# A change to a kernel

A Trainium2 kernel in raw Bass. Each change is traced through the code before it is run; then its result is given, and at the end why.

## The inputs

The reference program's inputs, by name, type and shape:

~~~text
L0_attn_x: float32 [2, 1024, 128]
L0_attn_Wq: float32 [128, 128]
L0_attn_Wk: float32 [128, 128]
L0_attn_Wv: float32 [128, 128]
L0_attn_Wo: float32 [128, 128]
L0_attn_W_down_kv: float32 [128, 32]
L0_attn_W_up_k: float32 [32, 128]
L0_attn_W_up_v: float32 [32, 128]
L0_ffn_router_w: float32 [160, 128]
L0_ffn_expert_bias: float32 [160]
L0_ffn_w_gate: float32 [160, 64, 128]
L0_ffn_w_down: float32 [160, 128, 64]
L0_ffn_w_gate_shared: float32 [64, 128]
L0_ffn_w_down_shared: float32 [128, 64]
L1_attn_M_init: float32 [128, 128]
L1_attn_eta_w: float32 [128]
L1_attn_eta_b: float32 [1]
L1_attn_alpha_w: float32 [128]
L1_attn_alpha_b: float32 [1]
L1_attn_gate_w: float32 [128]
L1_attn_gate_b: float32 [1]
L1_attn_vg_w1: float32 [128, 128]
L1_attn_vg_w2: float32 [128, 128]
L1_ffn_gate_w: float32 [8, 128]
L1_ffn_w13_weight: float32 [8, 512, 128]
L1_ffn_w2_weight: float32 [8, 128, 256]
~~~

## The kernel

This version passes the check below. Parts that the changes do not touch are left out, as marked.

~~~python
from contextlib import ExitStack
import concourse.bass as bass
import numpy as np
from concourse import mybir
F32 = mybir.dt.float32
BF16 = mybir.dt.bfloat16
F32R = mybir.dt.float32r
I32 = mybir.dt.int32
ALU = mybir.AluOpType
ACT = mybir.ActivationFunctionType
AX = mybir.AxisListType
P = 128
B, S, D = 2, 1024, 128
T = B * S
NT = T // P
G = 4
GW = T // G
TPG = NT // G
H, HD = 16, 8
NH = B * H
QT = S // P
LAT = 32
PAIRS = 9
CLAMP = 10000.0
DECAY = 0.01 * 0.01
SCALE = 1.0 / (float(np.sqrt(np.float32(D))) + 1e-8)
EPS = 1e-5
NE, EI, TOPK = 160, 64, 8
MT_N = NE * EI // P
ROUTED = 2.5
NCHUNK = 4
CE = NE // NCHUNK
PAIRS_C = CE // 2
CH = 64
NCH = S // CH
MAX_LR, MIN_DECAY, MAX_NORM, NORM_EPS = 0.2, 0.5, 30.0, 1e-5
NE2, FI2 = 8, 256
FT_N = NE2 * FI2 // P
RING = 8
BOUND = 40.0
TW = 2 * S - P
CREDIT = 2
class Link:
    def __init__(self, eng, sem):
        self.eng, self.sem, self.n, self.turn = eng, sem, 0, 0
    def sign(self, ins):
        ins.then_inc(self.sem, 1)
        self.n += 1
        return ins
    def wait(self):
        self.eng.wait_ge(self.sem, self.n + self.turn)
    def __call__(self, ins):
        self.sign(ins)
        self.wait()
        return ins
    def end_loop(self, turns, per_turn):
        self.n, self.turn = self.n + (turns - 1) * per_turn, 0
def build(nc, a, out):
    with ExitStack() as ctx:
        def sb(name, shape, dt=F32):
            return ctx.enter_context(nc.sbuf_tensor(name, shape, dt))
        def sem(name):
            return ctx.enter_context(nc.semaphore(name))
        def dram(name, shape, dt):
            return nc.dram_tensor(name, shape, dt, kind="Internal").ap()
        bank01 = ctx.enter_context(nc.psum_tensor("bank01", [P, 1024], F32))
        bank23 = ctx.enter_context(nc.psum_tensor("bank23", [P, 1024], F32))
        bank45 = ctx.enter_context(nc.psum_tensor("bank45", [P, 1024], F32))
        bank67 = ctx.enter_context(nc.psum_tensor("bank67", [P, 1024], F32))
        wide = [bank01, bank23, bank45, bank67]
        def bank(n):
            return wide[n // 2][:, (n % 2) * 512:(n % 2) * 512 + 512]
        x = sb("x", [P, NT, D])
        xn = sb("xn", [P, NT, D])
        xnT = sb("xnT", [P, T])
# ... lines 76 to 125 left out
        rest = [ring[:, (5 + u) * S:(5 + u) * S + TPG * NE].rearrange("p (t e) -> p t e", t=TPG) for u in range(2)]
# ... lines 127 to 130 left out
        c_tok_parts = [t.rearrange("p t (e i) -> p t e i", i=3) for t in c_tok]
# ... lines 132 to 149 left out
        vg2T = sb("vg2T", [P, D])
        ones = sb("ones", [P, P])
        root = sb("root", [P, NT])
        state = [sb(f"state{b}", [P, 2 * D]) for b in range(B)]
# ... lines 154 to 158 left out
        by_half = sb("by_half", [P, NT, 2])
        x_mean = sb("x_mean", [P, B * NCH])
        k_mean = sb("k_mean", [P, B * NCH])
        by_chunk = sb("by_chunk", [P, 4, B * NCH])
        first_half_ones = sb("first_half_ones", [P, P])
        steps = sb("steps", [P, NCH, B, 3])
        steps_flat = steps[:, :, :, :].rearrange("p n b c -> p (n b c)")
        step = [sb(f"step{u}", [P, B * 3]) for u in range(2)]
        silu_z = [sb(f"silu_z{b}", [P, CH]) for b in range(B)]
        h_sum = [sb(f"h_sum{b}", [P, 1]) for b in range(B)]
        m_sq = sb("m_sq", [P, B, D])
        m_norm = sb("m_norm", [P, 4, B])
        out_sum = [sb(f"out_sum{b}", [P, CH]) for b in range(B)]
        memT = big[:, 3 * T:4 * T]
        def across(ap, n):
            return bass.AP(ap.tensor, ap.offset, [list(ap.ap[0]), [0, n]])
        w_gate2 = sb("w_gate2", [P, NE2])
        r_max = sb("r_max", [P, NT])
        r_sum = sb("r_sum", [P, NT])
        soft = sb("soft", [P, NT, NE2])
        padded = ring[:, 4 * S + 0:4 * S + 512].rearrange("p (k t e) -> p k t e", k=2, t=NT)
        best = ring[:, 4 * S + 512:4 * S + 768].rearrange("p (k t e) -> p k t e", k=2, t=NT)
# ... lines 181 to 194 left out
        dve_link = sem("dve_link")
# ... lines 196 to 286 left out
        fold_psum = sem("fold_psum")
        fold_ready = sem("fold_ready")
        step_ready = sem("step_ready")
        state_ready = [sem(f"state_ready{b}") for b in range(B)]
        mz_psum = [sem(f"mz_psum{b}") for b in range(B)]
        mz_silu = [sem(f"mz_silu{b}") for b in range(B)]
        err_psum = [sem(f"err_psum{b}") for b in range(B)]
        old_psum = [sem(f"old_psum{b}") for b in range(B)]
        scale_ready = sem("scale_ready")
        out_copied = [sem(f"out_copied{b}") for b in range(B)]
        tok_sums = sem("tok_sums")
        out_psum = [sem(f"out_psum{b}") for b in range(B)]
        out_taken = [sem(f"out_taken{b}") for b in range(B)]
        rows_ready = sem("rows_ready")
        norm_psum = sem("norm_psum")
        norm_sq = sem("norm_sq")
        norm_ready = sem("norm_ready")
        mem_psum = sem("mem_psum")
        w1_loaded = sem("w1_loaded")
# ... lines 306 to 311 left out
        combine_ready = sem("combine_ready")
        xl_ready = sem("xl_ready")
        spread_ready = sem("spread_ready")
        c_cast = sem("c_cast")
        c_left = sem("c_left")
        c_psum = sem("c_psum")
# ... lines 318 to 329 left out
        acc_done = sem("acc_done")
        accT_ready = sem("accT_ready")
        acc_psum = sem("acc_psum")
        def x_dram(t):
            return t.rearrange("b (t p) d -> p (b t) d", p=P)
        def ready(eng, s, n):
            eng.wait_ge(s, n + (1 + CREDIT))
        def free(eng, s, n, buffers=2):
            eng.wait_ge(s, n + (1 + CREDIT - buffers))
        def logits1(g):
            return wide[2 + g % 2][:].rearrange("p (b e) -> p b e", b=2)[:, :, 0:2 * NE]
        block = ctx.enter_context(nc.Block())
        @block.sync
        def _(sp):
            for g in range(G):
                ts = slice(g * TPG, (g + 1) * TPG)
                sp.dma_start(x[:, ts, :], x_dram(a["x"])[:, ts, :]).then_inc(x_loaded, 16)
            for dst, src in ((wq[:], "wq"), (wk[:], "wk"), (wv[:], "wv"), (wo[:], "wo"), (w_down[:], "w_down"),
                             (w_up[:, 0:D], "w_up_k"), (w_up[:, D:2 * D], "w_up_v")):
                sp.dma_start(dst, a[src]).then_inc(w_loaded, 16)
            for dst, src in ((w_router[:], a["w_router"]), (w_shared[:], a["w_shared"]), (wd_shared[:], a["wd_shared"]),
                             (b_router[:], bass.AP(a["b_router"].tensor, 0, [[0, P], [1, NE]]))):
                sp.dma_start(dst, src).then_inc(w1_loaded, 16)
            sp.dma_start(b_tok[:], bass.AP(a["b_tok"].tensor, 0, [[0, P], [1, 3]])).then_inc(w2_loaded, 16)
            for dst, src in ((w_tok[:], "w_tok"), (m0[:], "m0"), (state[0][:, 0:D], "m0T"),
                             (state[1][:, 0:D], "m0T"), (vg1T[:], "vg1T"), (vg2[:], "vg2"), (vg2T[:], "vg2T")):
                sp.dma_start(dst, a[src]).then_inc(w2_loaded, 16)
            sp.dma_start(w_gate2[:], a["w_gate2"]).then_inc(w3_loaded, 16)
            def load_weights(name, m, u, loaded):
                w = a[name]
                sp.dma_start(w_raw[u][:, 0:w.shape[2]], w[bass.ds(m, 1), :, :].rearrange("m p n -> p (m n)")).then_inc(loaded[u], 16)
            for u in range(2):
                load_weights("w_exp", u, u, exp_loaded)
            def load_stacks(n, u):
                for v in range(2):
                    sp.dma_start(q_stack[v][u][0:PAIRS * HD, :], bass.AP(q_dram[v].tensor, n * (5 * HD * S),
                                                                         [[HD * S, 3], [S, 3 * HD], [1, S]]))\
                        .then_inc(stacks_loaded[u], 16)
                    sp.dma_start(k_stack[v][u][0:PAIRS * HD, :], bass.AP(k_dram[v].tensor, n * (3 * HD * S),
                                                                         [[0, 3], [S, 3 * HD], [1, S]]))\
                        .then_inc(stacks_loaded[u], 16)
# ... lines 371 to 417 left out
        def _(pool):
# ... lines 419 to 431 left out
            def norm(k):
                for g in range(G):
                    ts = slice(g * TPG, (g + 1) * TPG)
                    pool.wait_ge(var_ready, G * k + g + 1)
                    link(pool.tensor_scalar(rstd[:, ts], mv[:, ts, 1], EPS, None, ALU.add))
                    pool.tensor_tensor(rstd[:, ts], rstd[:, ts], half[:, ts], ALU.pow).then_inc(rstd_ready, 1)
# ... lines 438 to 450 left out
            link.sign(pool.memset(ring[:, 6 * S:8 * S], 0.0))
            link.wait()
            pool.sem_inc(stacks_zero, 1)
            pool.wait_ge(table, 5)
# ... lines 455 to 471 left out
            def take_values(n, u):
                pool.tensor_copy(v_cur[u][:, :, 0:HD], v_flat[:, bass.ds(n * (QT * HD), QT * HD)].rearrange("p (t d) -> p t d", t=QT))\
                    .then_inc(v_loaded, 1)
# ... lines 475 to 498 left out
            def split_weights(u, width, done):
                raw = w_raw[u][:, 0:width]
                link(pool.tensor_tensor(wh[u][:, 0:width], raw, across(ones[:, 0:1], width), ALU.mult))
                pool.tensor_tensor(wl[u][:, 0:width], w_raw[u][:, 0:width], wh[u][:, 0:width].bitcast(F32), ALU.subtract)\
                    .then_inc(done, 1)
# ... lines 504 to 531 left out
            for t in (hh, hl):
                for u in range(2):
                    link.sign(pool.tensor_copy(t[u][:], ring[:, 0:GW]))
            link.wait()
            pool.sem_inc(ffn_zero, 1)
            pool.wait_ge(steps_ready, 1)
            pool.sem_inc(step_ready, CREDIT)
            pool.sem_inc(norm_ready, CREDIT)
            with pool.Fori(0, NCH // 2) as i:
                for u in range(2):
# ... lines 542 to 546 left out
                    ready(pool, norm_sq, n)
                    pool.tensor_tensor(m_norm[:, 2, :], m_norm[:, 1, :], root[:, 0:B], ALU.pow).then_inc(norm_ready, 1)
            norm(3)
            pool.wait_ge(ffn_loaded[0], 16)
# ... lines 551 to 564 left out
        def _(act):
# ... lines 566 to 572 left out
            def norm(k):
                for g in range(G):
                    n = G * k + g
                    act.wait_ge(xnT_psum, n + 1)
                    cols = slice(g * GW, (g + 1) * GW)
                    if k % 2:
                        act.activation(xh[:, cols], bank(n % 2), ACT.Copy)
                    act.activation(xnT[:, cols], bank(n % 2), ACT.Copy).then_inc(xnT_ready, 1)
                    if k == 2:
                        act.wait_ge(xn_ready, n + 1)
                        act.activation(squares[:, cols], xn[:, g * TPG:(g + 1) * TPG, :].rearrange("p t d -> p (t d)"), ACT.Square)\
                            .then_inc(squares_ready, 1)
            def cast(g, i):
                if g >= 2 and i == 0:
                    act.wait_ge(parts_saved[g % 2], 16 * 16)
                for w in range(2):
                    act.wait_ge(folded_ready, 6 * g + 2 * i + w + 1)
                    act.activation(parts[g % 2][:, 2 + w, i, :], folded[:, 2 + w, :], ACT.Copy).then_inc(part_cast, 1)
            norm(0)
            for g in range(G):
                act.wait_ge(kv_psum, g + 1)
                act.activation(kvT, bank(3), ACT.Copy).then_inc(kv_ready, 1)
                act.wait_ge(q_psum, g + 1)
                if g >= 2:
                    act.wait_ge(parts_ready, g - 1)
                    act.wait_ge(folded_ready, 6 * (g - 1))
                act.activation(qk_f[g % 2][:, 0, :], bank(2), ACT.Copy, scale=SCALE).then_inc(q_ready, 1)
                if g:
                    cast(g - 1, 0)
                act.wait_ge(lat_psum, g + 1)
                act.activation(latT, bank(4)[0:LAT, :], ACT.Copy).then_inc(lat_ready, 1)
                act.wait_ge(k_psum, g + 1)
                act.activation(qk_f[g % 2][:, 1, :], bank(5), ACT.Copy).then_inc(k_ready, 1)
                if g:
                    cast(g - 1, 1)
# ... lines 608 to 636 left out
            with act.Else():
                act.sem_inc(exp_ready, CREDIT)
                act.sem_inc(prT_ready, CREDIT)
                with act.Fori(0, NH // 2) as i:
                    for c in range(2 * QT + 1):
# ... lines 642 to 648 left out
                        if c >= 1:
                            n = i * (2 * QT) + (c - 1)
                            ready(act, prT_psum, n)
                            free(act, o_psum, n)
                            act.activation(prT[(c - 1) % 2], wide[2][:], ACT.Copy).then_inc(prT_ready, 1)
            for g in range(G):
                act.wait_ge(oT_psum, g + 1)
                act.activation(oT[:, g * GW:(g + 1) * GW], bank(g % 2), ACT.Copy).then_inc(oT_ready, 1)
            norm(1)
            for g in range(G):
                ts = slice(g * TPG, (g + 1) * TPG)
                act.wait_ge(logit_ready, g + 1)
                act.activation(gates[:, ts, :], gates[:, ts, :], ACT.Sigmoid).then_inc(gate_ready, 1)
            for g in range(G):
                act.wait_ge(shared_psum, g + 1)
                if g >= 2:
                    act.wait_ge(shared_down, g - 1)
                if g < 2:
                    act.wait_ge(moe_zero, 1)
                act.activation(act_out[g % 2][0:EI], bank(4 + g % 2)[0:EI, :], ACT.Silu).then_inc(shared_act, 1)
            for g in range(G + 1):
                if g >= 1:
                    for k in range(NCHUNK):
                        act.wait_ge(c_psum, g)
                        act.activation(c_rows[0:3 * CE, k * T + (g - 1) * GW:k * T + g * GW],
                                       bank(4 + k).bitcast(BF16)[0:3 * CE, 0:GW], ACT.Copy).then_inc(c_ready, 1)
                if g < G:
                    r = rest[g % 2][:, :, :]
                    for i in range(3):
                        act.wait_ge(combine_ready if i == 0 else c_left, g + 1 if i == 0 else 2 * g + i)
                        act.activation(c_tok_parts[g % 2][:, :, :, i], r, ACT.Copy).then_inc(c_cast, 1)
            act.sem_inc(silu_ready, CREDIT)
            act.sem_inc(hh_ready, CREDIT - 1)
            def high_part(n, c, weighted, done, split):
                ready(act, weighted, n - 1)
                act.wait_ge(done, n + CREDIT)
                act.activation(hh[(c - 1) % 2][:], hid[(c - 1) % 2], ACT.Copy).then_inc(split, 1)
            with act.Fori(0, MT_N // 2) as i:
                for c in range(2 * G):
                    n = i * (2 * G) + c
                    ready(act, z_psum, n)
                    free(act, hid_ready, n)
                    act.activation(act_out[c % 2], bank(4 + c % 2), ACT.Silu).then_inc(silu_ready, 1)
                    high_part(n, c, hid_ready, down_done, hh_ready)
            high_part(MT_N * G, 0, hid_ready, down_done, hh_ready)
            for g in range(G):
                act.wait_ge(acc_done, 1)
                act.activation(accT[:, g * GW:(g + 1) * GW], bank(g), ACT.Copy).then_inc(accT_ready, 1)
            act.wait_ge(fold_psum, 1)
            link(act.activation(vg2_cat[:, 0:D], vg2T[:], ACT.Copy, scale=1.0 / CH))
            act.activation(vg2_cat[:, D:2 * D], bank(2)[:, 0:D], ACT.Copy, scale=1.0 / CH).then_inc(fold_ready, 1)
            for b in range(B):
                act.activation(state[b][:, D:2 * D], bank(2)[:, D:2 * D], ACT.Copy).then_inc(fold_ready, 1)
            norm(2)
            act.wait_ge(tok_psum, 1)
            for k in range(2):
                act.activation(tok[:, :, k], bank(3)[:, 0:2 * NT].rearrange("p (t k) -> p t k", k=2)[:, :, k], ACT.Sigmoid,
                               bias=b_tok[:, k:k + 1]).then_inc(tok_ready, 1)
            act.wait_ge(gate_psum, 1)
            act.activation(by_chunk[:, 0, :], bank(5)[:, 0:B * NCH], ACT.Sigmoid, bias=b_tok[:, 2:3]).then_inc(gate_row, 1)
            for b in range(B):
                act.sem_inc(mz_silu[b], CREDIT)
                act.sem_inc(out_copied[b], CREDIT)
            with act.Fori(0, NCH // 2) as i:
                for u in range(2):
                    n = i * 2 + u
                    ready(act, scale_ready, n)
                    for b in range(B):
                        ready(act, mz_psum[b], n)
                        act.activation(silu_z[b][:], bank(b)[:, 0:CH], ACT.Silu, scale=m_norm[:, 3, b:b + 1],
                                       accum_out=h_sum[b][:]).then_inc(mz_silu[b], 1)
                    for b in range(B):
                        ready(act, out_taken[b], n)
                        act.activation(memT[:, bass.ds(i * (2 * CH) + (b * S + u * CH), CH)], out_sum[b][:],
                                       ACT.Copy).then_inc(out_copied[b], 1)
            norm(3)
            act.wait_ge(shifted, 1)
            act.activation(soft[:], soft[:], ACT.Exp).then_inc(exp2_ready, 1)
            act.wait_ge(c2T_psum, 1)
            act.activation(c2_rows[0:3 * NE2, :], wide[2][:].bitcast(BF16)[0:3 * NE2, :], ACT.Copy).then_inc(c2T_ready, 1)
            act.sem_inc(silu2_ready, CREDIT)
            act.sem_inc(hh2_ready, CREDIT - 1)
            with act.Fori(0, NE2) as i:
                for c in range(2 * G):
# ... lines 733 to 738 left out
            for g in range(G):
                act.wait_ge(acc2_done, 1)
                act.activation(accT[:, g * GW:(g + 1) * GW], bank(g), ACT.Copy).then_inc(accT2_ready, 1)
        @block.tensor
        def _(pe):
            pe.wait_ge(consts, 1)
            def norm(k):
                for g in range(G):
                    n = G * k + g
                    pe.wait_ge(xn_ready, n + 1)
                    if g >= 2:
                        pe.wait_ge(xnT_ready, n - 1)
                    for t in range(TPG):
                        ins = pe.transpose(bank(n % 2)[:, t * P:(t + 1) * P], xn[:, g * TPG + t, :], ident[:])
                    ins.then_inc(xnT_psum, 1)
            def squares_of(g):
                if g == 0:
                    pe.wait_ge(stacks_zero, 1)
                for w in range(2):
                    pe.wait_ge(qk_sq_ready, 2 * g + w + 1)
                    if g:
                        pe.wait_ge(sq_taken, 2 * (g - 1) + w + 1)
                    pe.matmul(bank(7 * w)[0:H, :], head_ones[:], qk_sq[:, w, :], start=True, stop=True).then_inc(sq_psum, 1)
            norm(0)
            pe.wait_ge(w_loaded, 7 * 16)
            for g in range(G):
# ... lines 765 to 768 left out
                pe.matmul(bank(3), wk[:], cols, start=True, stop=False)
                pe.matmul(bank(3), wv[:], cols, start=False, stop=True).then_inc(kv_psum, 1)
                if g:
                    pe.wait_ge(q_ready, g)
# ... lines 773 to 831 left out
                def turn(n, u, half_):
                    if half_ == 0:
                        ready(pe, evac_ready, n)
                        free(pe, head_ready, n)
                    for t in range(2 * half_, 2 * half_ + 2):
                        ins = pe.transpose(bank(6 + u)[:, t * P:(t + 1) * P], evac[1 - u][:, t * P:(t + 1) * P], ident[:])
                    if half_ == 1:
                        ins.then_inc(evacT_psum, 1)
                def body(i, last):
                    for c in range(2 * QT):
                        if not last or c + 2 < 2 * QT:
                            scores(i, c + 2)
                        if c % 2:
                            products(i, c)
                        if c % QT in (2, 4):
                            turn(i * 2 + c // QT, c // QT, c % QT // 2 - 1)
# ... lines 848 to 903 left out
            def shared_sum(g):
                pe.wait_ge(shared_act, g + 1)
                pe.matmul(bank(g), wd_shared[:], act_out[g % 2][0:EI], start=True, stop=False, skip_group_check=True)\
                    .then_inc(shared_down, 1)
# ... lines 908 to 917 left out
            for g in range(G):
                if g >= 2:
                    pe.wait_ge(shared_act, g - 1)
                if g == 0:
                    pe.wait_ge(logit_ready, G)
                pe.matmul(bank(4 + g % 2)[0:EI, :], w_shared[:], xnT[:, g * GW:(g + 1) * GW], start=True, stop=True)\
                    .then_inc(shared_psum, 1)
                if g:
                    shared_sum(g - 1)
            shared_sum(G - 1)
            for g in range(G):
                pe.wait_ge(c_cast, 3 * (g + 1))
                if g == 0:
                    pe.wait_ge(shared_act, G)
                    pe.wait_ge(logit_ready, G)
                if g:
                    pe.wait_ge(c_ready, NCHUNK * g)
                for t in range(TPG):
                    for k in range(NCHUNK):
                        ins = pe.transpose(bank(4 + k).bitcast(BF16)[0:3 * CE, t * P:(t + 1) * P],
                                           c_tok[g % 2][:, t, k * 3 * CE:(k + 1) * 3 * CE], ident_b[:])
                ins.then_inc(c_psum, 1)
            pe.wait_ge(moe_zero, 1)
            pe.wait_ge(spread_ready, 1)
# ... lines 942 to 945 left out
            def three(out_, w, x_, stop, start=True):
                for k, (i, j) in enumerate(((0, 0), (1, 0), (0, 1))):
                    ins = pe.matmul(out_, w[i], x_[j], start=start and k == 0, stop=stop and k == 2,
                                    skip_group_check=not start)
                return ins
            def down_low(s_, at, n, ready_low):
                pe.wait_ge(ready_low, n + 4)
                return pe.matmul(bank(s_ % G), wh[s_ // G % 2][:, at:at + D], hl[s_ % 2][:], start=False, stop=False,
                                 skip_group_check=True)
            def down_high(s_, at, n, ready_high):
                ready(pe, ready_high, n)
                for w in (wh, wl):
                    ins = pe.matmul(bank(s_ % G), w[s_ // G % 2][:, at:at + D], hh[s_ % 2][:], start=False, stop=False,
                                    skip_group_check=True)
                return ins
            with pe.Fori(0, NCHUNK) as j:
                with pe.Fori(0, PAIRS_C // 2) as i:
                    for c in range(2 * G):
# ... lines 964 to 972 left out
                        pe.matmul(bank(6 + c % 2), spread[0:3 * CE, bass.ds(i * (2 * P) + u * P, P)],
                                  c_rows[0:3 * CE, bass.ds(j * T + g * GW, GW)], start=True, stop=True).then_inc(cb_psum, 1)
                        down_high((c - 2) % (2 * G), D, n - 2, hh_ready).then_inc(down_done, 1)
            for c in range(2):
# ... lines 977 to 1002 left out
            pe.wait_ge(km_ready, 1)
            pe.matmul(bank(5)[:, 0:B * NCH], across(w_tok[:, 2:3], P), k_mean[:], start=True, stop=True).then_inc(gate_psum, 1)
            pe.wait_ge(steps_ready, 1)
            pe.wait_ge(fold_ready, 1 + B)
# ... lines 1007 to 1012 left out
            with pe.Fori(0, NCH // 2) as i:
                for u in range(2):
                    n = i * 2 + u
                    chunk = [xnT[:, bass.ds(i * (2 * CH) + (b * S + u * CH), CH)] for b in range(B)]
                    for b in range(B):
                        free(pe, state_ready[b], n, 1)
                        pe.matmul(bank(b)[:, 0:CH], state[b][:, D:2 * D], chunk[b], start=True, stop=True).then_inc(mz_psum[b], 1)
                    free(pe, rows_ready, n, 1)
                    pe.matmul(bank(6)[:, 256:256 + B], ones[:], m_norm[:, 0, :], start=True, stop=True).then_inc(norm_psum, 1)
                    ready(pe, step_ready, n)
                    for b in range(B):
                        pe.matmul(bank(2 + b)[:, 0:2 * D], across(step[u][:, 3 * b + 2:3 * b + 3], P), state[b][:],
                                  start=True, stop=True).then_inc(old_psum[b], 1)
                    for b in range(B):
                        free(pe, out_taken[b], n, 1)
                        pe.matmul(bank(4 + b)[:, 0:CH], state[b][:, 0:D], chunk[b], start=True, stop=True)
                    for b in range(B):
                        ready(pe, mz_silu[b], n)
                        pe.matmul(bank(6 + b)[:, 0:2 * D], across(h_sum[b][:], P), vg2_cat[:], start=True, stop=True)\
                            .then_inc(err_psum[b], 1)
                    for b in range(B):
                        pe.matmul(bank(4 + b)[:, CH:2 * CH], vg2T[:], silu_z[b][:], start=True, stop=True).then_inc(out_psum[b], 1)
            for b in range(B):
                ready(pe, out_copied[b], NCH - 1)
            for g in range(G):
                for t in range(TPG):
                    ins = pe.transpose(bank(g)[:, t * P:(t + 1) * P], memT[:, g * GW + t * P:g * GW + (t + 1) * P], ident[:])
                ins.then_inc(mem_psum, 1)
            norm(3)
            pe.wait_ge(w3_loaded, 16)
            for t in range(NT):
                pe.wait_ge(xnT_ready, 3 * G + t // TPG + 1)
                ins = pe.matmul(bank(4)[:, t * NE2:(t + 1) * NE2], xnT[:, t * P:(t + 1) * P], w_gate2[:], start=True, stop=True)
            ins.then_inc(logit2_psum, 1)
            pe.wait_ge(c2_split, 1)
# ... lines 1048 to 1057 left out
            with pe.Fori(0, NE2) as i:
                for c in range(2 * G):
# ... lines 1060 to 1068 left out
                    free(pe, hid2_ready, n, 1)
                    pe.matmul(bank(6), spread2[:, bass.ds(i * P, P)], c2_rows[:, cols], start=True, stop=True).then_inc(c2_psum, 1)
                    down_high((c - 2) % (2 * G), 2 * D, n - 2, hh2_ready).then_inc(down2_done, 1)
            for c in range(2):
# ... lines 1073 to 1081 left out
        def _(dve):
            link = Link(dve, dve_link)
            def norm(k):
                for g in range(G + 1):
                    if g < G:
                        tiles = range(g * TPG, (g + 1) * TPG)
                        if k == 0:
                            dve.wait_ge(x_loaded, 16 * G)
                        else:
                            dve.wait_ge(x_ready, G * (k - 1) + g + 1)
                        for t in tiles:
                            link.sign(dve.bn_stats(stats[:, t, :], x[:, t, :]))
                        link.wait()
                        for t in tiles:
                            ins = dve.bn_aggr(mv[:, t, :], stats[:, t, :])
                            if t < tiles[-1]:
                                link.sign(ins)
                        link.wait()
                        ins.then_inc(var_ready, 1)
                    if g >= 1:
                        tiles = range((g - 1) * TPG, g * TPG)
                        dve.wait_ge(rstd_ready, G * k + g)
                        for t in tiles:
                            ins = dve.tensor_scalar(xn[:, t, :], x[:, t, :], mv[:, t, 0:1], rstd[:, t:t + 1], ALU.subtract, ALU.mult)
                            if t < tiles[-1]:
                                link.sign(ins)
                        link.wait()
                        ins.then_inc(xn_ready, 1)
                    if k % 2 and g >= 2:
                        low_x(k, g - 2)
                if k % 2:
                    for g in range(G - 1, G):
                        low_x(k, g)
            def low_x(k, g):
                cols = slice(g * GW, (g + 1) * GW)
                dve.wait_ge(xnT_ready, G * k + g + 1)
                dve.tensor_tensor(xl[:, cols], xnT[:, cols], xh[:, cols].bitcast(F32), ALU.subtract).then_inc(xl_ready, 1)
            link(dve.memset(evac[0][:], 0.0))
            for t, width in ((hh, GW), (hl, GW), (wh, 3 * D), (wl, 3 * D)):
# ... lines 1121 to 1123 left out
            def largest_squares(g):
                for w in range(2):
                    dve.wait_ge(sq_psum, 2 * g + w + 1)
                    dve.tensor_reduce(sq_max[:, w * G + g:w * G + g + 1], bank(7 * w)[0:H, :], AX.X, ALU.max).then_inc(sq_taken, 1)
            dve.wait_ge(table, 5)
            for g in range(G):
# ... lines 1130 to 1135 left out
                for w in range(2):
                    link.sign(dve.tensor_tensor(folded[:, w, :], qk_f[g % 2][:, 0, :], fold[:, w, o:o + GW], ALU.mult))
                link.wait()
                for i in range(3):
                    for w in range(2):
                        ins = dve.tensor_copy(parts[g % 2][:, w, i, :], folded[:, w, :])
                        if i < 2 or w == 0:
                            link.sign(ins)
                    link.wait()
                    if i < 2:
                        for w in range(2):
                            link.sign(dve.tensor_tensor(folded[:, w, :], folded[:, w, :], parts[g % 2][:, w, i, :], ALU.subtract))
                        link.wait()
                ins.then_inc(parts_ready, 1)
                if g:
# ... lines 1151 to 1157 left out
            link(dve.tensor_reduce(bound[0:1, 6:7], bank(5)[0:1, 0:H], AX.X, ALU.max))
            dve.scalar_tensor_tensor(bound[0:1, 0:1], bound[0:1, 5:6], 0.0, bound[0:1, 6:7], ALU.mult, ALU.add).then_inc(bound_sq, 1)
            dve.wait_ge(bound_psum, 3)
            link(dve.tensor_scalar(minus_bound[:], bank(4)[:, 0:1], -1.0, None, ALU.mult))
# ... lines 1162 to 1164 left out
            link(dve.tensor_tensor(corner[:], decay[:, diagonal], corner[:], ALU.mult))
            dve.tensor_scalar(flag[:], bound[0:1, 1:2], BOUND, None, ALU.is_le).then_inc(flag_ready, 1)
            dve.wait_ge(flag_ready, 1)
            fast = dve.value_load(flag[0:1, 0:1], min_val=0, max_val=1)
            with dve.If(fast == 1):
# ... lines 1170 to 1173 left out
                def diagonal_tile(i, c):
                    n, k = i * (2 * QT) + c, c % QT
                    ready(dve, first_half, n)
                    tile = wide[c % 2][:, k * P:(k + 1) * P]
                    dve.tensor_tensor(tile, tile, corner[:], ALU.mult).then_inc(corner_done, 1)
                def evacuate(i, c):
                    u = c // QT
                    n = i * 2 + u
                    dve.wait_ge(pv_done, i * (2 * QT) + (c + RING))
                    free(dve, evacT_psum, n)
                    dve.tensor_copy(evac[1 - u][:], bank(4 + 1 - u)).then_inc(evac_ready, 1)
                def finish(n, u, part):
# ... lines 1186 to 1190 left out
                    elif part == 1:
                        flink.wait()
                        flink.sign(dve.reciprocal(o_inv[:, u, :].rearrange("p (t h) -> p t h", t=4), o_sum[u][:, :, :, HD]))
                    else:
                        flink.wait()
                        for h in range(2):
                            inv = o_inv[:, u, h:QT:2]
# ... lines 1198 to 1200 left out
                            if h == 0:
                                flink.sign(ins)
                        flink.wait()
                        ins.then_inc(head_ready, 1)
                def body(i, last):
                    for c in range(2 * QT):
                        if not last or c + 2 < 2 * QT:
                            diagonal_tile(i, c + 2)
                        if c % QT == 0:
                            evacuate(i, c)
                        if c % QT >= 5:
                            finish(i * 2 + c // QT, c // QT, c % QT - 5)
# ... lines 1213 to 1225 left out
            with dve.Else():
# ... lines 1227 to 1230 left out
                with dve.Fori(0, NH // 2) as i:
                    per_turn = 2 * QT * 4
                    slink.turn = i * per_turn
                    for c in range(2 * QT + 2):
                        if c < 2 * QT:
# ... lines 1236 to 1243 left out
                            slink(dve.tensor_reduce(row[:, c % 2, 0:1], sc[c % 2], AX.X, ALU.max))
                            dve.tensor_scalar(row[:, c % 2, 1:2], row[:, c % 2, 0:1], -1.0, None, ALU.mult).then_inc(max_ready, 1)
                        if c >= 2:
                            n, u, q = i * (2 * QT) + (c - 2), (c - 2) // QT, (c - 2) % QT
# ... lines 1248 to 1250 left out
                            dve.tensor_scalar(o_heads[:, q, :, :].rearrange("p n d -> p (n d)")[:, bass.ds((i * 2 + (u + 1)) * HD, HD)], bank(6 + c % 2)[:, 0:HD],
                                              row[:, c % 2, 3:4], None, ALU.mult).then_inc(o_ready, 1)
                    assert slink.n == per_turn
                ready(dve, o_ready, NH * QT - 1)
                dve.sem_inc(o_all, 1)
            for g in range(G):
                ts = slice(g * TPG, (g + 1) * TPG)
                dve.wait_ge(y_psum, g + 1)
                dve.tensor_tensor(x[:, ts, :], x[:, ts, :], bank(2 + g % 2).rearrange("p (t d) -> p t d", t=TPG), ALU.add)\
                    .then_inc(x_ready, 1)
            norm(1)
            dve.wait_ge(w1_loaded, 4 * 16)
            def leave(g, i):
                r = rest[g % 2][:, :, :]
                dve.wait_ge(c_cast, 3 * g + i + 1)
                dve.tensor_tensor(r, r, c_tok_parts[g % 2][:, :, :, i], ALU.subtract).then_inc(c_left, 1)
            bias4 = bass.AP(b_router[:].tensor, b_router[:].offset, [list(b_router[:].ap[0]), [0, 2], [0, 2], [1, NE]])
            for g in range(G):
                dve.wait_ge(logit_psum, g + 1)
                v = gates[:, g * TPG:(g + 1) * TPG, :].rearrange("p (b t) e -> p b t e", b=2)
                dve.tensor_tensor(v, logits1(g).rearrange("p b (t e) -> p b t e", t=2), bias4, ALU.add).then_inc(logit_ready, 1)
            for g in range(G):
                tiles = range(g * TPG, (g + 1) * TPG)
                ts = slice(g * TPG, (g + 1) * TPG)
                dve.wait_ge(gate_ready, g + 1)
                for t in tiles:
                    link.sign(dve.max(top[:, t, :], gates[:, t, :]))
                link.wait()
                if g >= 2:
                    dve.wait_ge(c_cast, 3 * (g - 1))
                left = rest[g % 2]
                for t in tiles:
                    link.sign(dve.match_replace(left[:, t % TPG, :], top[:, t, :], gates[:, t, :], -1.0))
                if g:
                    leave(g - 1, 0)
                link(dve.tensor_reduce(top_sum[:, ts], top[:, ts, :], AX.X, ALU.add))
                link(dve.tensor_scalar(top_sum[:, ts], top_sum[:, ts], 1e-9, None, ALU.add))
                link(dve.reciprocal(top_inv[:, ts], top_sum[:, ts]))
                link(dve.tensor_scalar(top_inv[:, ts], top_inv[:, ts], -ROUTED, None, ALU.mult))
                link(dve.scalar_tensor_tensor(left[:, :, :], left[:, :, :], 0.0, gates[:, ts, :], ALU.max, ALU.subtract))
                inv = top_inv[:, ts]
                dve.tensor_tensor(left[:, :, :], left[:, :, :], bass.AP(inv.tensor, inv.offset, [list(inv.ap[0]), list(inv.ap[1]), [0, NE]]),
                                  ALU.mult).then_inc(combine_ready, 1)
                if g:
                    leave(g - 1, 1)
# ... lines 1296 to 1299 left out
            def low_part(n, c, high_ready, done, split):
                ready(dve, high_ready, n - 1)
                dve.wait_ge(done, n + (1 + CREDIT))
                dve.tensor_tensor(hl[(c - 1) % 2][:], hid[(c - 1) % 2], hh[(c - 1) % 2][:].bitcast(F32), ALU.subtract).then_inc(split, 1)
# ... lines 1304 to 1327 left out
            for g in range(G):
# ... lines 1329 to 1332 left out
                link(dve.tensor_copy(by_half[0:CH, ts, 0], inv_norm[0:CH, ts]))
                dve.tensor_copy(by_half[CH:P, ts, 1], inv_norm[CH:P, ts]).then_inc(by_half_ready, 1)
            dve.wait_ge(tok_sums, 1)
            sums = bank(6)[:, 0:4 * NT].rearrange("p (h t k) -> p h t k", h=2, k=2)
            link(dve.tensor_copy(tok[:, :, :], sums[:, 0, :, :]))
            for r, k in ((1, 0), (2, 1)):
                row_ = by_chunk[:, r, :].rearrange("p (t h) -> p t h", h=2)
                link.sign(dve.tensor_copy(row_[:, :, 0], tok[:, :, k]))
                link.sign(dve.tensor_tensor(row_[:, :, 1], sums[:, 1, :, k], tok[:, :, k], ALU.subtract))
            link.wait()
            rows = [by_chunk[:, k, :] for k in range(4)]
            link(dve.tensor_scalar(rows[2], rows[2], -(1.0 - MIN_DECAY) / CH, 1.0 - MIN_DECAY, ALU.mult, ALU.add))
# ... lines 1345 to 1348 left out
            by_batch = lambda ap: ap.rearrange("p (b n) -> p b n", b=B)
            link(dve.scalar_tensor_tensor(by_step[2], by_batch(x_mean[:]), 1.0 / CH, by_batch(k_mean[:]), ALU.mult, ALU.subtract))
            dve.wait_ge(gate_row, 1)
            link(dve.tensor_tensor(rows[3], rows[2], rows[0], ALU.mult))
            link(dve.tensor_scalar(by_step[0], by_batch(rows[3]), -1.0, 1.0, ALU.mult, ALU.add))
            link(dve.scalar_tensor_tensor(rows[1], rows[1], MAX_LR / CH, rows[0], ALU.mult, ALU.mult))
            dve.tensor_tensor(by_step[1], by_batch(k_mean[:]), by_batch(rows[1]), ALU.mult).then_inc(steps_ready, 1)
            for b in range(B):
                dve.sem_inc(state_ready[b], CREDIT)
                dve.sem_inc(out_taken[b], CREDIT)
            for t in (rows_ready, norm_sq, scale_ready):
                dve.sem_inc(t, CREDIT)
            dve.wait_ge(fold_ready, 1 + B)
            first, per_turn = link.n, 2 * (2 + 4 * B)
            with dve.Fori(0, NCH // 2) as i:
                link.turn = i * per_turn
                for u in range(2):
                    n = i * 2 + u
                    ready(dve, norm_psum, n)
                    dve.tensor_copy(m_norm[:, 1, :], bank(6)[:, 256:256 + B]).then_inc(norm_sq, 1)
                    ready(dve, step_ready, n)
                    for b in range(B):
                        link.sign(dve.tensor_scalar(kept[b], state[b][:], step[u][:, 3 * b:3 * b + 1], None, ALU.mult))
                    link.wait()
                    for b in range(B):
                        ready(dve, old_psum[b], n)
                        link.sign(dve.scalar_tensor_tensor(kept[b], bank(2 + b)[:, 0:2 * D], step[u][:, 3 * b + 1:3 * b + 2],
                                                           kept[b], ALU.mult, ALU.add))
                        if b == 0:
                            ready(dve, norm_ready, n)
                            link(dve.tensor_scalar(m_norm[:, 3, :], m_norm[:, 2, :], 1e-6, None, ALU.add))
                            link(dve.reciprocal(m_norm[:, 3, :], m_norm[:, 3, :]))
                            dve.tensor_scalar(m_norm[:, 3, :], m_norm[:, 3, :], MAX_NORM, 1.0, ALU.mult, ALU.min)\
                                .then_inc(scale_ready, 1)
                    link.wait()
                    ready(dve, scale_ready, n)
                    for b in range(B):
                        link.sign(dve.tensor_scalar(kept[b], kept[b], m_norm[:, 3, b:b + 1], None, ALU.mult))
                    link.wait()
                    for b in range(B):
                        ready(dve, err_psum[b], n)
                        dve.scalar_tensor_tensor(state[b][:], bank(6 + b)[:, 0:2 * D], step[u][:, 3 * b + 1:3 * b + 2],
                                                 kept[b], ALU.mult, ALU.add).then_inc(state_ready[b], 1)
                        ready(dve, state_ready[b], n)
                        ins = dve.tensor_tensor_reduce(m_sq[:, b, :], state[b][:, 0:D], state[b][:, 0:D], 1.0, 0.0,
                                                       ALU.mult, ALU.add, m_norm[:, 0, b:b + 1])
                        if b == B - 1:
                            ins.then_inc(rows_ready, 1)
                    for b in range(B):
                        ready(dve, out_psum[b], n)
                        free(dve, out_copied[b], n, 1)
                        link(dve.tensor_copy(out_sum[b][:], bank(4 + b)[:, CH:2 * CH]))
                        dve.scalar_tensor_tensor(out_sum[b][:], bank(4 + b)[:, 0:CH], m_norm[:, 3, b:b + 1], out_sum[b][:],
                                                 ALU.mult, ALU.add).then_inc(out_taken[b], 1)
                assert link.n - first == per_turn, (link.n - first, per_turn)
            link.end_loop(NCH // 2, per_turn)
            for g in range(G):
                ts = slice(g * TPG, (g + 1) * TPG)
                dve.wait_ge(mem_psum, g + 1)
                dve.tensor_tensor(x[:, ts, :], x[:, ts, :], bank(g).rearrange("p (t d) -> p t d", t=TPG), ALU.add)\
                    .then_inc(x_ready, 1)
            norm(3)
            def by_row(ap, n):
                return bass.AP(ap.tensor, ap.offset, [list(ap.ap[0]), list(ap.ap[1]), [0, n]])
            logits = bank(4)[:, 0:NT * NE2].rearrange("p (t e) -> p t e", t=NT)
            dve.wait_ge(logit2_psum, 1)
# ... lines 1415 to 1423 left out
            def mark_two(k):
                for t in range(NT):
                    link.sign(dve.max(best[:, k, t, :], padded[:, k, t, :]))
                link.wait()
                link(dve.tensor_copy(taken[:, k, :, 0:2], best[:, k, :, 0:2]))
                for t in range(NT):
                    link.sign(dve.match_replace(marked[:, k, t, :], taken[:, k, t, :], padded[:, k, t, :], -2.0))
                link.wait()
            mark_two(0)
            link(dve.tensor_scalar(marked[:, 0, :, :], marked[:, 0, :, :], -2.0, None, ALU.is_equal))
            for k in range(2):
                link.sign(dve.tensor_tensor(padded[:, 1, :, k:8:2], soft[:, :, k:8:2], marked[:, 0, :, 0:4], ALU.mult))
            link.wait()
            mark_two(1)
            link(dve.tensor_scalar(marked[:, 1, :, :], marked[:, 1, :, :], -2.0, None, ALU.is_equal))
# ... lines 1439 to 1470 left out
def kernel(**inputs):
# ... lines 1472 to 1492 left out
    a = {k[3:]: nc.dram_tensor(k, v.shape, mybir.dt.from_np(v.dtype), kind="ExternalInput").ap() for k, v in arrays.items()}
    out = nc.dram_tensor("out", (B, S, D), F32, kind="ExternalOutput").ap()
# ... lines 1495 to 1497 left out
~~~

## The check

Each version is built for the chip and then run in the instruction-level simulator with its race detector on. The run must end, and the outputs must be finite and agree with the reference within bounds. A version can fail by a data race, a semaphore race, a deadlock, NaN or inf, wrong values, a read of memory that it has not written, or a refusal by the build. The simulator fills memory that was never written with NaN and refuses most reads of bytes that still belong to an earlier tile.

## Change 1, to the kernel above

~~~diff
--- before.py
+++ after.py
@@ -168,7 +168,7 @@
         h_sum = [sb(f"h_sum{b}", [P, 1]) for b in range(B)]
         m_sq = sb("m_sq", [P, B, D])
         m_norm = sb("m_norm", [P, 4, B])
-        out_sum = [sb(f"out_sum{b}", [P, CH]) for b in range(B)]
+        scaled_x = [sb(f"scaled_x{b}", [P, CH]) for b in range(B)]
         memT = big[:, 3 * T:4 * T]
         def across(ap, n):
             return bass.AP(ap.tensor, ap.offset, [list(ap.ap[0]), [0, n]])
@@ -293,7 +293,7 @@
         err_psum = [sem(f"err_psum{b}") for b in range(B)]
         old_psum = [sem(f"old_psum{b}") for b in range(B)]
         scale_ready = sem("scale_ready")
-        out_copied = [sem(f"out_copied{b}") for b in range(B)]
+        x_scaled = sem("x_scaled")
         tok_sums = sem("tok_sums")
         out_psum = [sem(f"out_psum{b}") for b in range(B)]
         out_taken = [sem(f"out_taken{b}") for b in range(B)]
@@ -336,6 +336,8 @@
             eng.wait_ge(s, n + (1 + CREDIT))
         def free(eng, s, n, buffers=2):
             eng.wait_ge(s, n + (1 + CREDIT - buffers))
+        def casts_done(g, i):
+            return (max(1, 3 * g), 3 * g + 2, min(3 * g + 4, 3 * G))[i]
         def logits1(g):
             return wide[2 + g % 2][:].rearrange("p (b e) -> p b e", b=2)[:, :, 0:2 * NE]
         block = ctx.enter_context(nc.Block())
@@ -666,17 +668,26 @@
                 if g < 2:
                     act.wait_ge(moe_zero, 1)
                 act.activation(act_out[g % 2][0:EI], bank(4 + g % 2)[0:EI, :], ACT.Silu).then_inc(shared_act, 1)
+            def cast_weights(g, i):
+                if i == 0:
+                    act.wait_ge(combine_ready, g + 1)
+                    if g >= 2:
+                        act.wait_ge(c_psum, g - 1)
+                else:
+                    act.wait_ge(c_left, 2 * g + i)
+                act.activation(c_tok_parts[g % 2][:, :, :, i], rest[g % 2][:, :, :], ACT.Copy).then_inc(c_cast, 1)
             for g in range(G + 1):
+                if g < G:
+                    cast_weights(g, 0)
+                if g >= 1:
+                    cast_weights(g - 1, 2)
+                if g < G:
+                    cast_weights(g, 1)
                 if g >= 1:
                     for k in range(NCHUNK):
                         act.wait_ge(c_psum, g)
                         act.activation(c_rows[0:3 * CE, k * T + (g - 1) * GW:k * T + g * GW],
                                        bank(4 + k).bitcast(BF16)[0:3 * CE, 0:GW], ACT.Copy).then_inc(c_ready, 1)
-                if g < G:
-                    r = rest[g % 2][:, :, :]
-                    for i in range(3):
-                        act.wait_ge(combine_ready if i == 0 else c_left, g + 1 if i == 0 else 2 * g + i)
-                        act.activation(c_tok_parts[g % 2][:, :, :, i], r, ACT.Copy).then_inc(c_cast, 1)
             act.sem_inc(silu_ready, CREDIT)
             act.sem_inc(hh_ready, CREDIT - 1)
             def high_part(n, c, weighted, done, split):
@@ -708,7 +719,7 @@
             act.activation(by_chunk[:, 0, :], bank(5)[:, 0:B * NCH], ACT.Sigmoid, bias=b_tok[:, 2:3]).then_inc(gate_row, 1)
             for b in range(B):
                 act.sem_inc(mz_silu[b], CREDIT)
-                act.sem_inc(out_copied[b], CREDIT)
+                act.sem_inc(out_taken[b], CREDIT)
             with act.Fori(0, NCH // 2) as i:
                 for u in range(2):
                     n = i * 2 + u
@@ -718,9 +729,9 @@
                         act.activation(silu_z[b][:], bank(b)[:, 0:CH], ACT.Silu, scale=m_norm[:, 3, b:b + 1],
                                        accum_out=h_sum[b][:]).then_inc(mz_silu[b], 1)
                     for b in range(B):
-                        ready(act, out_taken[b], n)
-                        act.activation(memT[:, bass.ds(i * (2 * CH) + (b * S + u * CH), CH)], out_sum[b][:],
-                                       ACT.Copy).then_inc(out_copied[b], 1)
+                        ready(act, out_psum[b], n)
+                        act.activation(memT[:, bass.ds(i * (2 * CH) + (b * S + u * CH), CH)], bank(4 + b)[:, 0:CH],
+                                       ACT.Copy).then_inc(out_taken[b], 1)
             norm(3)
             act.wait_ge(shifted, 1)
             act.activation(soft[:], soft[:], ACT.Exp).then_inc(exp2_ready, 1)
@@ -926,7 +937,7 @@
                     shared_sum(g - 1)
             shared_sum(G - 1)
             for g in range(G):
-                pe.wait_ge(c_cast, 3 * (g + 1))
+                pe.wait_ge(c_cast, casts_done(g, 2))
                 if g == 0:
                     pe.wait_ge(shared_act, G)
                     pe.wait_ge(logit_ready, G)
@@ -1023,17 +1034,18 @@
                     for b in range(B):
                         pe.matmul(bank(2 + b)[:, 0:2 * D], across(step[u][:, 3 * b + 2:3 * b + 3], P), state[b][:],
                                   start=True, stop=True).then_inc(old_psum[b], 1)
+                    ready(pe, x_scaled, n)
                     for b in range(B):
                         free(pe, out_taken[b], n, 1)
-                        pe.matmul(bank(4 + b)[:, 0:CH], state[b][:, 0:D], chunk[b], start=True, stop=True)
+                        pe.matmul(bank(4 + b)[:, 0:CH], state[b][:, 0:D], scaled_x[b][:], start=True, stop=False)
                     for b in range(B):
                         ready(pe, mz_silu[b], n)
                         pe.matmul(bank(6 + b)[:, 0:2 * D], across(h_sum[b][:], P), vg2_cat[:], start=True, stop=True)\
                             .then_inc(err_psum[b], 1)
                     for b in range(B):
-                        pe.matmul(bank(4 + b)[:, CH:2 * CH], vg2T[:], silu_z[b][:], start=True, stop=True).then_inc(out_psum[b], 1)
+                        pe.matmul(bank(4 + b)[:, 0:CH], vg2T[:], silu_z[b][:], start=False, stop=True).then_inc(out_psum[b], 1)
             for b in range(B):
-                ready(pe, out_copied[b], NCH - 1)
+                ready(pe, out_taken[b], NCH - 1)
             for g in range(G):
                 for t in range(TPG):
                     ins = pe.transpose(bank(g)[:, t * P:(t + 1) * P], memT[:, g * GW + t * P:g * GW + (t + 1) * P], ident[:])
@@ -1262,7 +1274,7 @@
             dve.wait_ge(w1_loaded, 4 * 16)
             def leave(g, i):
                 r = rest[g % 2][:, :, :]
-                dve.wait_ge(c_cast, 3 * g + i + 1)
+                dve.wait_ge(c_cast, casts_done(g, i))
                 dve.tensor_tensor(r, r, c_tok_parts[g % 2][:, :, :, i], ALU.subtract).then_inc(c_left, 1)
             bias4 = bass.AP(b_router[:].tensor, b_router[:].offset, [list(b_router[:].ap[0]), [0, 2], [0, 2], [1, NE]])
             for g in range(G):
@@ -1277,7 +1289,7 @@
                     link.sign(dve.max(top[:, t, :], gates[:, t, :]))
                 link.wait()
                 if g >= 2:
-                    dve.wait_ge(c_cast, 3 * (g - 1))
+                    dve.wait_ge(c_cast, casts_done(g - 2, 2))
                 left = rest[g % 2]
                 for t in tiles:
                     link.sign(dve.match_replace(left[:, t % TPG, :], top[:, t, :], gates[:, t, :], -1.0))
@@ -1355,8 +1367,7 @@
             dve.tensor_tensor(by_step[1], by_batch(k_mean[:]), by_batch(rows[1]), ALU.mult).then_inc(steps_ready, 1)
             for b in range(B):
                 dve.sem_inc(state_ready[b], CREDIT)
-                dve.sem_inc(out_taken[b], CREDIT)
-            for t in (rows_ready, norm_sq, scale_ready):
+            for t in (rows_ready, norm_sq, scale_ready, x_scaled):
                 dve.sem_inc(t, CREDIT)
             dve.wait_ge(fold_ready, 1 + B)
             first, per_turn = link.n, 2 * (2 + 4 * B)
@@ -1380,8 +1391,13 @@
                             link(dve.reciprocal(m_norm[:, 3, :], m_norm[:, 3, :]))
                             dve.tensor_scalar(m_norm[:, 3, :], m_norm[:, 3, :], MAX_NORM, 1.0, ALU.mult, ALU.min)\
                                 .then_inc(scale_ready, 1)
+                            ready(dve, scale_ready, n)
+                            for k in range(B):
+                                link.sign(dve.tensor_scalar(scaled_x[k][:], xnT[:, bass.ds(i * (2 * CH) + (k * S + u * CH), CH)],
+                                                            m_norm[:, 3, k:k + 1], None, ALU.mult))
+                            link.wait()
+                            dve.sem_inc(x_scaled, 1)
                     link.wait()
-                    ready(dve, scale_ready, n)
                     for b in range(B):
                         link.sign(dve.tensor_scalar(kept[b], kept[b], m_norm[:, 3, b:b + 1], None, ALU.mult))
                     link.wait()
@@ -1394,12 +1410,6 @@
                                                        ALU.mult, ALU.add, m_norm[:, 0, b:b + 1])
                         if b == B - 1:
                             ins.then_inc(rows_ready, 1)
-                    for b in range(B):
-                        ready(dve, out_psum[b], n)
-                        free(dve, out_copied[b], n, 1)
-                        link(dve.tensor_copy(out_sum[b][:], bank(4 + b)[:, CH:2 * CH]))
-                        dve.scalar_tensor_tensor(out_sum[b][:], bank(4 + b)[:, 0:CH], m_norm[:, 3, b:b + 1], out_sum[b][:],
-                                                 ALU.mult, ALU.add).then_inc(out_taken[b], 1)
                 assert link.n - first == per_turn, (link.n - first, per_turn)
             link.end_loop(NCH // 2, per_turn)
             for g in range(G):
~~~

### Trace

1. The hunks in order:
 - `out_sum[b]` becomes `scaled_x[b]`, [P, 64] F32, the same size.
 - `out_copied[b]` becomes one semaphore, `x_scaled`.
 - `casts_done(g, i)` is new.
 - ACT: the casts of `rest` into `c_tok` are interleaved over g. The `c_rows` copies now follow them.
 - ACT: it credits `out_taken[b]`, copies bank 4+b columns 0:64 into `memT`, and increments `out_taken[b]`.
 - PE: `c_cast` waits use `casts_done`. It waits on `x_scaled`, multiplies `scaled_x`, and accumulates the `vg2T` product into bank 4+b. The wait after the loop is on `out_taken`.
 - DVE: `leave` and the reuse wait use `casts_done`. It writes `scaled_x` inside `b == 0`, the `scale_ready` wait moves there, and the final output block goes.

2. Do the cast counts match? ACT order is (0,0)=1, (0,1)=2, (1,0)=3, (0,2)=4, (1,1)=5, (2,0)=6, (1,2)=7, (2,1)=8, (3,0)=9, (2,2)=10, (3,1)=11, (3,2)=12. `casts_done(g,0)` gives 1, 3, 6, 9. `casts_done(g,1)` gives 2, 5, 8, 11. `casts_done(g,2)` gives 4, 7, 10, 12. All agree.

3. Can the cast pipeline lock?
 - (0,1) needs `c_left` 1, from `leave(0,0)` at DVE g=1, which needs `c_cast` 1. (1,0) needs `combine_ready` 2, posted before `leave(0,1)`. (0,2) needs `c_left` 2.
 - (1,1) needs `c_left` 3, from `leave(1,0)` at g=2. DVE there first waits for `c_cast` 4, already issued by ACT.
 - (2,1) needs `c_left` 5, behind the wait for 7, which is (1,2) and precedes it. (3,1) and (3,2) need `c_left` 7 and 8, whose last `leave` calls lie in omitted lines. The printed part has no cycle.

4. Is `c_tok` overwritten too early? (2,0) writes `c_tok[0]` after `act.wait_ge(c_psum, g - 1)`, that is 1. This marks completion of the transposes of group 0. (3,0) waits for 2. PE for group 1 needs `c_cast` 7 and `c_ready` 4, both issued by ACT before that. `rest[g % 2]` is rewritten only after (g-2,2). These reads are closed.

5. Link count: before, one u had 2 kept + 2 old + 2 scale + 2 kept scale + 2 output copies = 10. Now the last 2 are gone and 2 `scaled_x` signs come in. `per_turn` = 2·(2+8) = 20 still holds.

6. Who writes what `scaled_x` reads? `xnT` comes from ACT `norm(2)`. DVE has passed `dve.wait_ge(gate_row, 1)`, whose activation follows `norm(2)` on ACT. The Trainium skill gives ScalarE a strict FIFO, so these writes precede it. `m_norm[:, 3, k]` is guarded by `ready(dve, scale_ready, n)`. All operands are SBUF F32, legal for VectorE.

7. `x_scaled` values: the credit is 2, and each n adds 1 by `dve.sem_inc` after `link.wait()`, so the data is complete. PE at n=0 waits for 3, at n=7 for 10, at n=15 for 18. Each value is reached in the same trip. Overwrite at n+1: DVE passed `err_psum[b]` for n. Those matmuls follow both `scaled_x` matmuls in PE order, and the Trainium skill says matmuls complete in program order (TensorE page). Closed.

8. `out_taken`: ACT credits 2. PE at n waits for n+2: 2 at n=0, 17 at n=15. After the loop it waits for 18, the total. ACT waits `out_psum` at n+3, the value DVE formerly awaited.

9. PSUM accumulation: bank 4+b gets `start=True, stop=False` on 0:64, then `start=False, stop=True` on 0:64. The `start=True` matmuls in between go to banks 5, 6 or 7, or to bank 4 before its second part, never clearing an open group in the same bank. Bits stay set, so the second product adds. Algebraically state·(x·s) equals (state·x)·s, because s is one value per batch on all partitions. ACT reads bank 4 after `out_psum[0]` while PE may write bank 5, a different bank.

10. In-loop trips: is there a cycle? DVE needs `old_psum[0]` and `norm_ready` before `x_scaled`. PE issues both old matmuls and the norm matmul before waiting. ACT needs `scale_ready`, posted just before. No cycle. `m_norm[:, 3, :]` is rewritten at n+1 after both `err_psum` waits, each behind `mz_silu`, so the ACT reads are finished. `silu_z[b]` is rewritten after `mz_psum[b]` of n+1, behind the PE read. Both close.

11. Which orders went with the removed DVE block? Formerly its `out_taken` increment came after every bank read by DVE in that trip. ACT waited for it, and PE waited for ACT's `out_copied` after the loop. Now `out_taken` comes from ACT alone. After the loop PE runs `pe.transpose(bank(g)[:, t * P:(t + 1) * P], ...)` for g = 0..3, over banks 0 to 3. The last accesses at n=15 must be traced for each.
 - Banks 0 and 1: last read by ACT's silu, before its `out_taken` increments. Ordered.
 - Bank 2: read by DVE's `scalar_tensor_tensor` for b=0. It is signed, and the following `link(...)` waits cover it before `scale_ready`. ACT waits for `scale_ready`. Ordered.
 - Bank 3: read by the same instruction for b=1, issued after the whole `if b == 0` body, hence after `dve.sem_inc(x_scaled, 1)`. What does PE wait for that follows this read?

12. Waits of PE at n=15 and after: `state_ready[b]` at 17 and `rows_ready` at 17, both from n=14; `step_ready`; `x_scaled` at 18, before the bank 3 read; `out_taken` at 17; `mz_silu` at 18; then `out_taken` at 18. The last comes from ACT, which needs `scale_ready` 18, `mz_psum` and `out_psum`. None depends on DVE's b=1 read. DVE posts completion later only through its link, `state_ready[b]` = 18 and `rows_ready` = 18, and PE does not await these. Pool lines 542 to 546 are omitted; its printed increment there feeds `norm_ready`, needed before the b=1 read.

13. So the transpose for g=3, writing bank 3 on all partitions, is unordered with DVE reading `bank(2 + b)[:, 0:2 * D]` at b=1, n=15: same bank and same bytes. In trips 0 to 14 the next write of bank 3 is the old matmul of n+1, after `free(pe, state_ready[b], n, 1)`. This closes all trips except the last. The read probably finishes first in time, yet nothing enforces it. The Trainium skill describes the engines as unsynchronized apart from semaphores, and a bank overlap of PE write and DVE read as an error (PSUM page).

14. Remaining places: bank 4 is reused for `logit2` after ACT's reads. Banks 6 and 7, read by DVE at n=15, are not written until after `norm(3)`, whose `xn_ready` comes from DVE. `memT` is read after `out_taken` 18. These hold.

15. Weighing: counts, dataflow and accumulation close. The one open pair is DVE's final read of bank 3 against PE's transposes after the loop, whose order was lost with the removed output block. A detector that follows semaphore ordering should report it. The forecast is a data race.

Verdict before the run: it fails with a data race (chance of passing: 10 in 100).

### Result

The version failed with a data race.

~~~text
PsumBankConflict: PSUM bank conflict (core 0): PE WRITE(bank23) and the earlier DVE READ(bank23) both use PSUM bank 3, partitions 0-31, and nothing orders them: the earlier instruction is DVE instruction #1710 and engine PE is only synchronized with DVE instructions through #1709.
Prior Instruction I-4804 : DVE TensorScalarPtr wait:S[old_psum1]>=R[DVE_tmp_4762] out=[dt.float32@ring_set+7424:[[8192, 128], [1, 256]]] in=[dt.float32@bank23_set+512:[[1024, 128], [1, 256]], dt.float32@step1_set+4:[[6, 128], [1, 1]], dt.float32@ring_set+7424:[[8192, 128], [1, 256]]] op0=AluOpType.mult reverse0=False op1=AluOpType.add reverse1=False apply_transpose=False is_tensor_scalar_addr=False is_scalar_tensor_tensor=True is_tensor_tensor_scan=False negate_second_output=False  update:S[dve_link]++1
Current Instruction I-2989 :  PE Matmult out=[dt.float32@bank23_set+512:[[1024, 128], [1, 128]]] in=[dt.float32@ident_set:[[128, 128], [1, 128]], dt.float32@big_set+7680:[[8192, 128], [1, 128]]] start_tensor_calc=True stop_tensor_calc=True is_transpose=True tile_size=(128, 128) tile_position=(0, 0) 
~~~

## Trying a fix

Step 13 found this fault: I-4804 is DVE's n=15 b=1 read of `bank(2 + b)`, and I-2989 is PE's g=3 transpose into bank 3. A wait for `state_ready[b]` at 18 supplies the order, since DVE's links cover that read before either increment.

~~~diff
--- before.py
+++ after.py
@@ -1047,4 +1047,5 @@
             for b in range(B):
                 ready(pe, out_taken[b], NCH - 1)
+                ready(pe, state_ready[b], NCH - 1)
             for g in range(G):
                 for t in range(TPG):
~~~

Both `state_ready` semaphores end at 2 + 16 = 18, exactly what `ready` awaits for `NCH - 1`. Their final increments need `err_psum`, already issued by PE, so no cycle arises. DVE's bank 3 read completes before them through `link.wait()`. No link count or space changes. The remaining risk is a later conflict hidden by this stop; the printed reuse of banks 4 to 7 is ordered, so a pass is likely. Chance of passing: 91 in 100.

The patched version passed the check.

The pass confirms that the added waits order the last trip's read before the transposes and that nothing behind it fails; the patched version was not run on a chip. It cures the fault and leaves the change whole. It gives up the overlap of the transposes into banks 0 to 3 with DVE's last state updates. `state_ready[0]` alone would already cover the read, since both `kept` links precede it.

## Why change 1 failed

The rule is the simulator's: two engines may use one PSUM bank in the same quadrant of 32 partitions only where something orders them. On a chip, an overlap there raises a hardware error, and the colliding read mostly returns wrong data. Before the change, `out_taken[b]` came from DVE behind the `link.wait()` that covers both bank reads, and reached PE through ACT's `out_copied[b]`. Whether a chip would collide is a matter of timing.

The trace in hindsight. The forecast of a data race was right, and so was the forecast of the patched version. Steps 11 to 13 decided it. Step 9 is false in "or to bank 4 before its second part": between bank 4's two matmuls the `start=True` ones go to banks 5, 6 and 7 only. Step 11 is false in "after every bank read by DVE in that trip": `out_taken[0]` came before the bank 5 reads, and only `out_taken[1]` came after all. Neither touches the finding. Step 3 leaned on left-out `leave` calls and step 12 on left-out Pool lines. The message bears out step 12, and the pass of the patched version settles the casts and the accumulation for the simulator.

To carry over. When a change removes a signal of a loop trip or moves it to another engine, list for every PSUM bank or buffer reused after the loop which final-trip accesses each remaining wait covers. A wait at the top of the next trip protects nothing after the last one.
